# A change to a kernel

A Trainium2 kernel in raw Bass. Each change is traced through the code before it is run; then its result is given, and at the end why.

## The inputs

From the reference program:

~~~python
kernel_name = 'mk_recurrent_d1_jaxref_r8_88a42d'
~~~

The reference program's inputs, by name, type and shape:

~~~text
L0_attn_hidden_states: float32 [8, 512, 256]
L0_attn_Wq: float32 [256, 32, 64]
L0_attn_bq: float32 [32, 64]
L0_attn_Wk: float32 [256, 8, 64]
L0_attn_bk: float32 [8, 64]
L0_attn_Wv: float32 [256, 8, 64]
L0_attn_bv: float32 [8, 64]
L0_attn_Wo: float32 [32, 64, 256]
L0_attn_bo: float32 [256]
L0_attn_sinks: float32 [32]
L0_ffn_weight: float32 [256, 256]
L0_ffn_weight_scale: float32 []
L0_ffn_bias: float32 [256]
~~~

## The kernel

This version passes the check below. Parts that the changes do not touch are left out, as marked.

~~~python
from contextlib import ExitStack
import numpy as np
import concourse.bass as bass
import concourse.mybir as mybir
F32 = mybir.dt.float32
F32R = mybir.dt.float32r
BF16 = mybir.dt.bfloat16
U32 = mybir.dt.uint32
ALU = mybir.AluOpType
ACT = mybir.ActivationFunctionType
AX = mybir.AxisListType
P = 128
BATCH, SEQ, M = 8, 512, 256
HEADS, KV, D = 32, 8, 64
GROUP = HEADS // KV
TILES = SEQ // P
KT = M // P
HALF = D // 2
QUAD = P // HALF
# ... lines 20 to 28 left out
SCALE = D ** -0.25
# ... lines 30 to 43 left out
Q_IN = 16 * 2
# ... lines 45 to 50 left out
def upto(eng, sem, count):
    if count > 0:
        eng.wait_ge(sem, count)
# ... lines 54 to 61 left out
def real(step):
    return 0 <= step < STEPS
# ... lines 64 to 85 left out
def gated_window_attention(nc, x, w_all, b_q, b_k, b_v, w_o, b_o, sinks, w_ffn, w_scale, b_ffn, rope_cos, rope_sin,
# ... lines 87 to 90 left out
    with ExitStack() as ctx:
# ... lines 92 to 101 left out
        v_bias = sb("v_bias", [P, KV * D], F32)
        ffn_bias = sb("ffn_bias", [P, M], F32)
        out_bias = sb("out_bias", [P, M], F32)
        cos = sb("cos", [P, SEQ], F32)
        sin = sb("sin", [P, SEQ], F32)
# ... lines 107 to 113 left out
        x_res = sb("x_res", [P, TILES, M], F32)
        xq = sb("xq", [P, TILES, M], BF16)
        xT_hi = sb("xT_hi", [P, KT, SEQ], F32R)
        xT_lo = sb("xT_lo", [P, KT, SEQ], F32R)
        xqT = sb("xqT", [P, KT, SEQ], F32R)
# ... lines 119 to 133 left out
        q_even = sb("q_even", [P, SEQ], F32)
        ident_raw = q_even[:, 0:P]
        q_odd = sb("q_odd", [P, SEQ], F32)
        q_first = sb("q_first", [P, SEQ], F32)
        q_second = sb("q_second", [P, SEQ], F32)
        q_first_hi = sb("q_first_hi", [P, SEQ], F32)
        q_second_hi = sb("q_second_hi", [P, SEQ], F32)
        k_first = sb("k_first", [P, SEQ], F32)
        k_second = sb("k_second", [P, SEQ], F32)
        k_first_hi = sb("k_first_hi", [P, SEQ], F32)
        k_second_hi = sb("k_second_hi", [P, SEQ], F32)
        qT_full = sb("qT_full", [P, 2, GROUP, SEQ], F32R)
        qT_high = sb("qT_high", [P, 2, GROUP, SEQ], F32R)
        kT_high = sb("kT_high", [P, 3, SEQ], F32R)
        kT_low = sb("kT_low", [P, 3, SEQ], F32R)
        v = sb("v", [P, V_SLOTS, TILES, DV], F32)
        ones = v[0:1, V_SLOTS - 1, :, :].rearrange("p t d -> p (t d)")[:, 0:P]
        neg_parts = sb("neg_parts", [P, 2, 2, NR], F32R)
        junk = sb("junk", [P, 2, 3 * P], BF16)
        row_max = sb("row_max", [P, 2, 2, GROUP], F32)
# ... lines 154 to 159 stand in the diff
        oT_hi = sb("oT_hi", [P, 2, KT * P], F32R)
        oT_lo = sb("oT_lo", [P, 2, KT * P], F32R)
        def bank(name):
# ... lines 163 to 176 left out
        s_w_lo_done = sem("w_lo_done")
# ... lines 178 to 180 left out
        s_row_bn = sem("row_bn")
        s_row_stat = sem("row_stat")
# ... lines 183 to 185 left out
        s_row_done = sem("row_done")
# ... lines 187 to 204 left out
        s_ffn_exp = sem("ffn_exp")
# ... lines 206 to 218 left out
        s_odd_done = sem("odd_done")
        s_rope = sem("rope")
        s_first_hi = sem("first_hi")
        s_second_hi = sem("second_hi")
        s_first_lo = sem("first_lo")
        s_second_lo = sem("second_lo")
        s_qT_first_in = sem("qT_first_in")
        s_qT_second_in = sem("qT_second_in")
# ... lines 227 to 257 left out
        turns = [(k_bias[:, :], b_k), (cos[:, :], rope_cos), (sin[:, :], rope_sin), (q_bias[:, :], b_q)]
# ... lines 259 to 264 left out
        chunks += [(w_o[:, j * wide:(j + 1) * wide], wo_hi[:, j * wide:(j + 1) * wide],
                    wo_lo[:, j * wide:(j + 1) * wide]) for j in range(O_CHUNKS)]
        chunks.insert(FFN_CHUNK, (w_ffn, ffn_hi[:, :], ffn_lo[:, :]))
        spare = [prob_all[:, i * wide:(i + 1) * wide] for i in range(3)] + \
            [buf[:, :, :].rearrange("p t m -> p (t m)") for buf in (gate, x_res, ffn_e, x_late)]
        chunk_at_first = (0, 1, 2, 3, 6, 6, 2, 5, 6, 6, 4)
        x_at_first = (4, 0, 1, 3, 4, 3, 4)
        def raw(n):
            return spare[chunk_at_first[n]]
        def first_x(m):
            return spare[x_at_first[m - 1]].rearrange("p (t m) -> p t m", m=M)
        @block.sync
        def _(sp):
            def load_first_x(m):
                sp.dma_start(first_x(m), x_rows[m]).then_inc(first_x_in[m - 1], 16)
            def load_chunk(n):
                sp.dma_start(raw(n), chunks[n][0]).then_inc(chunk_in[n], 16)
            def keys_high_in(t):
                quad, r = t // QUAD, slice(t % QUAD, P, QUAD)
                sp.wait_ge(s_k_hi, 2 * quad + 2)
                upto(sp, s_score_pe, NB * (t - 2))
                upto(sp, s_kT_high_in, K_HIGH_IN * t)
                for row, part in ((0, k_first_hi), (HALF, k_second_hi), (D, k_first_hi), (D + HALF, k_second_hi)):
                    sp.dma_start(kT_high[row:row + HALF, t % 3, :].bitcast(F32), part[r, :]).then_inc(s_kT_high_in, 16)
            def keys_low_in(t):
                quad, r = t // QUAD, slice(t % QUAD, P, QUAD)
                sp.wait_ge(s_k_lo, 2 * quad + 2)
                upto(sp, s_score_pe, NB * (t - 2))
                upto(sp, s_kT_low_in, K_LOW_IN * t)
# ... lines 294 to 313 stand in the diff
                upto(sp, s_qT_high_in, 16 * b)
                sp.dma_start(qT_high[0:D, b % 2, :, :].bitcast(F32), qT_full[D:2 * D, b % 2, :, :].bitcast(F32)) \
                    .then_inc(s_qT_high_in, 16)
            def result(n, j):
                sp.wait_ge(s_fin_done, n * 2 + j + 1)
                sp.dma_start(out_t[n][:, 2 * j:2 * j + 2, :], x_res[:, 2 * j:2 * j + 2, :]).then_inc(s_out_put, 16)
            def step(it):
# ... lines 321 to 327 left out
                if real(t) and k == 2:
                    keys_high_in(t)
                    keys_low_in(t)
# ... lines 331 to 336 stand in the diff
                    load_first_x(6)
                if it == 1:
                    sp.wait_ge(s_row_done, 5)
                    load_first_x(7)
# ... lines 341 to 347 stand in the diff
                    keys_low_in(t)
                if k == 0 and n >= 1:
                    result(n - 1, 0)
# ... lines 351 to 357 left out
                if it == 2:
                    sp.wait_ge(s_row_done, 7)
                    load_chunk(10)
                if it == 6 or k == 4 and 1 <= n < BATCH:
# ... lines 362 to 365 left out
                    sp.dma_start(x_res[:, :, :], x_t[n]).then_inc(s_res_got, 16)
# ... lines 367 to 373 left out
            load_chunk(3)
            for dst, src in turns:
                sp.dma_start(dst, src).then_inc(s_turn_in, 16)
            load_first_x(1)
            for dst, src in consts:
                sp.dma_start(dst, src).then_inc(s_const_in, 16)
            sp.wait_ge(s_w_lo_done, 1)
            load_first_x(2)
            load_chunk(4)
            sp.wait_ge(s_late_lo_done, low_count(2))
            load_chunk(6)
            sp.wait_ge(s_w_lo_done, 2)
            load_first_x(3)
            load_chunk(FFN_CHUNK)
# ... lines 388 to 397 stand in the diff
            sp.wait_ge(s_out_put, 32 * BATCH)
        @block.gpsimd
        def _(pool):
# ... lines 401 to 412 left out
            def rstd_of(i):
                pool.wait_ge(s_ln_stat, i + 1)
                nc.gpsimd.tensor_tensor(rstd[:, :], moments[:, :, 1], eps_all[:, 0:TILES], ALU.add).then_inc(s_ln_eps, 1)
                pool.wait_ge(s_ln_eps, i + 1)
                nc.gpsimd.tensor_tensor(rstd[:, :], rstd[:, :], minus_half_all[:, 0:TILES], ALU.pow).then_inc(s_ln_rstd, 1)
            def rows_rstd(first, last):
                pool.wait_ge(s_row_stat, last)
                i = slice((first - 1) * TILES, last * TILES)
                nc.gpsimd.tensor_tensor(x_rstd[:, i], x_moments[:, i, 1], eps_all[:, i], ALU.add).then_inc(s_row_eps, 1)
                pool.wait_ge(s_row_eps, 2 if first > 1 else 1)
                nc.gpsimd.tensor_tensor(x_rstd[:, i], x_rstd[:, i], minus_half_all[:, i], ALU.pow) \
                    .then_inc(s_row_rstd, 1)
            def chunk_low(n):
                pool.wait_ge(s_w_hi_done, high_count(n))
                _, hi, lo = chunks[n]
# ... lines 428 to 447 stand in the diff
                    .then_inc(s_rope, 1)
                pool.wait_ge(s_rope, 5)
# ... lines 450 to 461 stand in the diff
                    .then_inc(s_k_summed, 1)
                nc.gpsimd.tensor_tensor(k_second[:, :], k_second[:, :], k_second_hi[:, :], ALU.add) \
                    .then_inc(s_k_summed, 1)
            def keys_low(quad):
                pool.wait_ge(s_k_hi, 2 * quad + 2)
                nc.gpsimd.tensor_tensor(k_first[:, :], k_first[:, :], k_first_hi[:, :], ALU.subtract) \
                    .then_inc(s_k_lo, 1)
                nc.gpsimd.tensor_tensor(k_second[:, :], k_second[:, :], k_second_hi[:, :], ALU.subtract) \
                    .then_inc(s_k_lo, 1)
            def finish(n, j):
                pool.wait_ge(s_gated, n * 2 + j + 1)
                pool.wait_ge(s_res_got, 16 * n + 16)
                nc.gpsimd.tensor_tensor(x_res[:, 2 * j:2 * j + 2, :], x_res[:, 2 * j:2 * j + 2, :],
                                        gate[:, 2 * j:2 * j + 2, :], ALU.add).then_inc(s_fin_done, 1)
            def cut(c, q):
                for n, k in enumerate(BLOCKS[q]):
# ... lines 478 to 481 left out
                    pr = prob[:, q % 2 * 3 + n, :].rearrange("p (h n) -> p h n", h=GROUP)
# ... lines 483 to 486 left out
            def step(it):
# ... lines 488 to 491 left out
                for q in range(TILES):
                    if (k, q) == (1, 2) and 1 <= n < BATCH - 1:
                        rstd_of(n + 1)
                    if it == 0 and q == 0:
                        chunk_low(4)
# ... lines 497 to 517 left out
                    if it == 0 and q == 0:
                        chunk_low(FFN_CHUNK)
                    if it == 0 and q == 3:
                        chunk_low(5)
# ... lines 522 to 525 left out
                    if it == 1 and q == 3:
                        chunk_low(8)
                    if it == 3 and q == 0:
                        chunk_low(9)
                    if it == 3 and q == 3:
                        chunk_low(10)
            rstd_of(0)
            chunk_low(2)
            chunk_low(3)
            keys_sum(0)
            first_sums()
# ... lines 537 to 548 stand in the diff
        def _(act):
            def chunk_high(n):
                act.wait_ge(chunk_in[n], 16)
                if n == FFN_CHUNK:
                    act.wait_ge(s_const_in, 16 * len(consts))
                    nc.scalar.activation(raw(n), raw(n), ACT.Copy, scale=scale_w[:, 0:1]).then_inc(s_w_scaled, 1)
                    act.wait_ge(s_w_scaled, 1)
                nc.scalar.activation(chunks[n][1], raw(n), ACT.Copy).then_inc(s_w_hi_done, 1)
            act.wait_ge(s_id_ready, 3)
            nc.scalar.activation(ident_b[:, :], ident_raw, ACT.Copy).then_inc(s_id_ready, 1)
            nc.scalar.activation(ident_r[:, :], ident_raw, ACT.Copy).then_inc(s_id_ready, 1)
            def x_high(m, k):
                act.wait_ge(s_xT_pe, m * KT + k + 1)
                nc.scalar.activation(xT_hi[:, k, :], ring[2 - k][:, :], ACT.Copy).then_inc(s_xT_hi_done, 1)
            def xq_turned(m, k):
                act.wait_ge(s_xqT_pe, m * KT + k + 1)
                nc.scalar.activation(xqT[:, k, :], ring[2 - k][:, :], ACT.Copy).then_inc(s_xqT_done, 1)
            def scale_x(m):
# ... lines 567 to 569 left out
                nc.scalar.activation(x_in[:, :, :], x_in[:, :, :], ACT.Copy, scale=inv_scale[:, 0:1]) \
                    .then_inc(s_x_scaled, 1)
            def ffn_exp(n, j):
                act.wait_ge(s_ffn_clamped, n * 2 + j + 1)
                e = ffn_e if n else ffn_e_first
                nc.scalar.activation(e[:, :, :], e[:, :, :], ACT.Exp, scale=-1.0) \
                    .then_inc(s_ffn_exp, 1)
            def exps(c, q, n):
                act.wait_ge(s_score_pe, NB * c + FIRST[q] + n + 1)
                nc.scalar.activation(prob[:, q % 2 * 3 + n, :], score[(FIRST[q] + n) % 2][:, :], ACT.Exp) \
                    .then_inc(s_exp_done, 1)
            def even_out(a):
                act.wait_ge(s_q_pe, 2 * a + 1)
                act.wait_ge(s_rope, 6 * (a - 1) + 2)
                nc.scalar.activation(q_even[:, :], (acc[1] if a == 2 else ring[1])[:, :], ACT.Identity,
                                     bias=q_bias[:, a % KV * 2:a % KV * 2 + 1]).then_inc(s_even_done, 1)
            def odd_out(a):
                act.wait_ge(s_q_pe, 2 * a + 2)
                upto(act, s_rope, 6 * a)
                nc.scalar.activation(q_odd[:, :], (acc[0] if a == 2 else ring[1])[:, :], ACT.Identity,
# ... lines 590 to 599 stand in the diff
                nc.scalar.activation(k_first_hi[:, :].bitcast(F32R), k_first[:, :], ACT.Copy).then_inc(s_k_hi, 1)
            def keys_second_high(quad):
                nc.scalar.activation(k_second_hi[:, :].bitcast(F32R), k_second[:, :], ACT.Copy).then_inc(s_k_hi, 1)
            def max_rows(s, pair):
                act.wait_ge(s_max_turned_pe, 2 * s + pair + 1)
                for h in range(GROUP):
                    last = nc.scalar.activation(qT_high[D:D + NR, s % 2, h, pair * 2 * P:(pair + 1) * 2 * P],
                                                ring[2][0:NR, 0:2 * P], ACT.Copy, scale=ident[0:NR, h:h + 1])
# ... lines 608 to 616 left out
            def negated(s, pair):
                act.wait_ge(s_max_done, TILES * GROUP * s + 2 * GROUP * (pair + 1))
                upto(act, s_max_turned_pe, 2 * s + pair - 1)
                nc.scalar.activation(neg_parts[:, pair, :, :], row_max[:, pair, :, :], ACT.Copy, scale=-1.0) \
                    .then_inc(s_neg_done, 1)
            def o_high(c, q):
                act.wait_ge(s_oT_pe, TILES * c + q + 1)
                nc.scalar.activation(oT_hi[:, q % 2, :], ring[2][:, 0:KT * P], ACT.Copy).then_inc(s_oT_hi_done, 1)
            def step(it):
# ... lines 626 to 628 left out
                for q in range(TILES):
                    other = chunk_at(n, k, q)
                    if it == 0 and q == 0:
                        act.wait_ge(s_late_lo_done, low_count(6))
                        act.wait_ge(s_row_done, 3)
# ... lines 634 to 644 left out
                    if q == 3 and it >= 0 and real(a):
                        second_high(a)
# ... lines 647 to 649 left out
                    if other is not None and other[0] == "xq":
# ... lines 651 to 654 left out
                    if q == 1 and real(it):
                        sinks_out(it, 1)
                    if q == 3 and real(b):
# ... lines 658 to 671 stand in the diff
                    if it == -1 and q == 0:
# ... lines 673 to 678 stand in the diff
                        chunk_high(8)
                    if it == 2 and q == 3:
                        chunk_high(9)
                    if it == 3 and q == 2:
# ... lines 683 to 690 stand in the diff
                        scale_x(n + 1)
            chunk_high(0)
            chunk_high(1)
# ... lines 694 to 699 left out
            first_high(0)
            second_high(0)
# ... lines 702 to 704 left out
        def _(dve):
# ... lines 706 to 708 left out
            def moments_of(i):
                upto(dve, s_xn_done, i)
# ... lines 711 to 715 left out
            def normalise(i, buf, tiles):
                dve.wait_ge(s_ln_rstd, i + 1)
                for t in tiles:
                    last = nc.vector.tensor_scalar(buf[:, t, :], buf[:, t, :], moments[:, t, 0:1], rstd[:, t:t + 1],
                                                   ALU.subtract, ALU.mult)
# ... lines 721 to 739 left out
            def survey_min(m):
                i = ROWS + (m - 1) * TILES
                nc.vector.tensor_reduce(x_ends[:, i:i + TILES], first_x(m), AX.X, ALU.min).then_inc(s_row_done, 1)
# ... lines 743 to 745 left out
            def widest():
                dve.wait_ge(s_row_rstd, 2)
                dve.wait_ge(s_row_done, BATCH - 1)
# ... lines 749 to 751 left out
                nc.vector.tensor_tensor(ends, ends, mean, ALU.subtract).then_inc(s_row_self, 1)
                dve.wait_ge(s_row_self, 2)
                nc.vector.tensor_tensor(ends, ends, rstds, ALU.mult).then_inc(s_row_self, 1)
# ... lines 755 to 757 left out
            def chunk_low(n):
                dve.wait_ge(s_w_hi_done, high_count(n))
                _, hi, lo = chunks[n]
                nc.vector.tensor_tensor(lo, raw(n), hi.bitcast(F32), ALU.subtract).then_inc(s_w_lo_done, 1)
# ... lines 762 to 771 left out
            def quantise(m, j):
                val, big = x_in[:, 2 * j:2 * j + 2, :], ffn_e[:, :, :]
                dve.wait_ge(s_quant_self, 6 * m + 3 * j + 2)
                nc.vector.tensor_tensor(val, val, big, ALU.add).then_inc(s_quant_self, 1)
            def quantised(m, j):
# ... lines 777 to 779 left out
                nc.vector.tensor_tensor(xq[:, 2 * j:2 * j + 2, :], val, big, ALU.subtract).then_inc(s_xq_done, 1)
            def x_low(m, k):
                dve.wait_ge(s_xT_hi_done, KT * m + k + 1)
                nc.vector.tensor_tensor(xT_lo[:, k, :], ring[2 - k][:, :], xT_hi[:, k, :].bitcast(F32),
                                        ALU.subtract).then_inc(s_xT_lo_done, 1)
            def ffn_bias_on(n, j):
                upto(dve, s_fin_done, (n - 1) * 2 + j + 1)
                dve.wait_ge(s_ffn_pe, n * 2 + j + 1)
                nc.vector.tensor_tensor(gate[:, 2 * j:2 * j + 2, :],
                                        ring[2][:, :].rearrange("p (t m) -> p t m", t=2),
                                        ffn_bias[:, :].rearrange("p (a m) -> p a m", a=1)
                                        .broadcast_to([P, 2, M]), ALU.add).then_inc(s_ffn_z, 1)
# ... lines 792 to 798 left out
            def ffn_one_more(n, j):
                dve.wait_ge(s_ffn_exp, n * 2 + j + 1)
                e = ffn_e if n else ffn_e_first
                nc.vector.tensor_scalar(e[:, :, :], e[:, :, :], 1.0, None, ALU.add).then_inc(s_ffn_sum, 1)
            def ffn_invert(n, j, part):
                if part == 0:
                    dve.wait_ge(s_ffn_sum, n * 2 + j + 1)
                e = (ffn_e if n else ffn_e_first)[:, part // 2, part % 2 * P:(part % 2 + 1) * P]
                nc.vector.reciprocal(e, e).then_inc(s_ffn_inverse, 1)
            def ffn_gate(n, j):
# ... lines 809 to 811 left out
                nc.vector.tensor_tensor(pair, pair, e[:, :, :], ALU.mult).then_inc(s_gate_done, 1)
            def gated(n, j):
# ... lines 814 to 820 left out
                nc.vector.tensor_tensor(sums, acc[j][:, :].rearrange("p (t m) -> p t m", t=2),
                                        out_bias[:, :].rearrange("p (a m) -> p a m", a=1).broadcast_to([P, 2, M]),
                                        ALU.add).then_inc(s_fin_read, 1)
                dve.wait_ge(s_fin_read, n * 2 + j + 1)
                nc.vector.tensor_tensor(pair, sums, pair, ALU.mult).then_inc(s_gated, 1)
# ... lines 826 to 838 left out
            def first_queries_turn(odd):
                dve.wait_ge(s_q_pe, odd + 1)
                parts = ((q_second_hi, sin), (q_odd, cos)) if odd else ((q_first, cos), (q_second, sin))
                for dst, turn in parts:
                    nc.vector.scalar_tensor_tensor(dst[:, :], score[odd][:, :], q_bias[:, odd:odd + 1], turn[:, :],
                                                   ALU.add, ALU.mult).then_inc(s_rope, 1)
            def values(m, t):
# ... lines 846 to 851 left out
                nc.vector.tensor_tensor(v[:, last, t, 0:D], bank[:, (KV - 1) * D:], v_bias[:, (KV - 1) * D:],
                                        ALU.add).then_inc(s_v_done, 1)
# ... lines 854 to 864 left out
            def normalised(c, q):
# ... lines 866 to 874 left out
                nc.vector.tensor_tensor(o_norm[:, :, :], pv[:, :, 0:D],
                                        rden[:, :].rearrange("p (h a) -> p h a", a=1).broadcast_to([P, GROUP, D]),
                                        ALU.mult).then_inc(s_norm_done, 1)
            def o_low(c, q):
                dve.wait_ge(s_oT_hi_done, TILES * c + q + 1)
                nc.vector.tensor_tensor(oT_lo[:, q % 2, :], ring[2][:, 0:KT * P], oT_hi[:, q % 2, :].bitcast(F32),
                                        ALU.subtract).then_inc(s_oT_lo_done, 1)
# ... lines 882 to 892 left out
            def beside(it, n, k, q):
# ... lines 894 to 898 left out
                if n == 0:
                    if it == 0:
                        if q == 0:
                            survey_spread(4)
                        elif q == 1:
                            survey_max(4)
                        elif q == 2:
# ... lines 906 to 908 left out
                    elif it == 1:
# ... lines 910 to 912 left out
                        elif q == 1:
                            survey_spread(6)
                        elif q == 2:
# ... lines 916 to 918 left out
                    elif it == 2:
                        if q == 0:
                            survey_spread(7)
                        elif q == 1:
                            survey_max(7)
                        elif q == 2:
# ... lines 925 to 927 left out
                    elif (k, q) == (3, 0):
                        largest()
                    elif (k, q) == (3, 1):
                        dve.wait_ge(s_late_lo_done, low_count(FFN_CHUNK))
                        exponents(0, 0)
                    elif (k, q) == (3, 2):
                        quantise(0, 0)
                        quantised(0, 0)
                    elif (k, q) == (3, 3):
                        exponents(0, 1)
                    elif (k, q) == (4, 0):
                        quantise(0, 1)
                    elif (k, q) == (4, 1):
                        quantised(0, 1)
                    elif (k, q) == (4, 3):
                        dve.wait_ge(s_x_got, 32)
                        statistics(x_in, range(TILES))
# ... lines 945 to 969 stand in the diff
                if (k, q) in ((1, 0), (1, 1)) and 1 <= n and m < BATCH:
                    if q == 0:
                        dve.wait_ge(s_x_got, 16 * (m + 1))
# ... lines 973 to 981 left out
                if 2 <= k <= 5 and 1 <= n < BATCH:
                    j, slot = k // 2 - 1, k % 2 * TILES + q
                    if slot == 2:
                        ffn_clamp(n, j)
                    elif slot == 3:
                        ffn_one_more(n, j)
                    elif slot == 4:
                        ffn_invert(n, j, 0)
                        ffn_invert(n, j, 1)
                    elif slot >= 6:
                        ffn_invert(n, j, slot - 4)
                if m < BATCH:
                    if (k, q) == (6, 2):
                        exponents(m, 0)
                    elif (k, q) == (6, 3):
                        quantise(m, 0)
                    elif (k, q) == (7, 0):
                        quantised(m, 0)
                        exponents(m, 1)
                    elif (k, q) == (7, 2):
                        quantise(m, 1)
                    elif (k, q) == (7, 3):
                        quantised(m, 1)
            def step(it):
                n, k = it // KV, it % KV
                b = it + 1
                for q in range(TILES):
# ... lines 1009 to 1011 left out
                    first = (k, q) == (KV - 1, 1) and it >= 0 and other is not None
                    if first:
# ... lines 1014 to 1019 left out
                    if other is not None and it >= 0 and not first:
                        if other[0] == "k":
                            keys_turn(other[1], other[2])
                        elif other[0] == "v":
# ... lines 1024 to 1046 left out
            nc.vector.memset(kT_low[D:D + 32, :, :].bitcast(F32), 1.0).then_inc(s_ones_ready, 1)
# ... lines 1048 to 1076 left out
        def _(pe):
# ... lines 1078 to 1087 left out
            def ffn(n, j):
# ... lines 1089 to 1091 left out
                for t in range(2):
                    tile = 2 * j + t
                    for k in range(KT):
                        for part in (ffn_hi, ffn_lo):
                            last = nc.tensor.matmul(ring[2][:, t * M:(t + 1) * M], xqT[:, k, tile * P:(tile + 1) * P],
                                                    part[:, k * M:(k + 1) * M], start=(k == 0 and part is ffn_hi),
                                                    stop=(k == KT - 1 and part is ffn_lo))
                last.then_inc(s_ffn_pe, 1)
            def project(col, done, bank):
# ... lines 1101 to 1105 left out
                last.then_inc(done, 1)
            def project_values(t, bank):
                products = [(xs, w, k) for k in range(KT)
                            for xs, w in ((xT_hi, w_hi), (xT_hi, w_lo), (xT_lo, w_hi))]
                for n, (xs, w, k) in enumerate(products):
                    last = nc.tensor.matmul(bank[:, :], xs[:, k, t * P:(t + 1) * P], w[:, k, W_V:W_V + KV * D],
                                            start=(n == 0), stop=(n == len(products) - 1))
                last.then_inc(s_v_pe, 1)
            def turn_over(count):
                for _ in range(count):
                    nc.tensor.matmul(score[0][:, :], ident_r[:, :], xT_hi[:, 0, :], start=True, stop=True)
            def warm(count):
                for _ in range(count):
                    nc.tensor.matmul(acc[1][:, 0:P], ident_r[:, :], ident_r[:, :], start=True, stop=True)
            def queries(a, odd):
                if a == 0:
                    pe.wait_ge(s_late_lo_done, low_count(3))
                elif a == 2:
                    if odd:
                        pe.wait_ge(s_v_done, 2)
                elif odd:
                    pe.wait_ge(s_even_done, a)
                else:
                    upto(pe, s_max_done, TILES * GROUP * (a - 1) - GROUP)
# ... lines 1130 to 1134 left out
            def turn_max(s, pair):
                pe.wait_ge(s_neg_done, 2 * s + pair + 1)
                upto(pe, s_max_rows_done, 2 * s + pair)
# ... lines 1138 to 1143 left out
            def score_rows(b, q, h, it, slot, order):
                if q == 0 and h == 0:
                    pe.wait_ge(s_qT_first_in, Q_IN * (b + 1))
                    pe.wait_ge(s_qT_second_in, Q_IN * (b + 1))
                    pe.wait_ge(s_kT_high_in, K_HIGH_IN * (b + 1))
                    if b == 0:
                        pe.wait_ge(s_k_turned, 4)
                if h == 1 and b == 0 and q == 0:
# ... lines 1152 to 1158 stand in the diff
                done = TILES * GROUP * b + GROUP * q
                if h == 0:
                    upto(pe, s_max_done, done - GROUP + heads_at(*back(it, slot, 1)).index(2) + 1)
                elif h == 1:
                    upto(pe, s_max_done, done)
                else:
                    pe.wait_ge(s_max_done, done + order.index(h - 2) + 1)
                k0, cols = window(q)
                nc.tensor.matmul(ring[h % 2][:, 0:cols], qT_full[:, b % 2, h, q * P:(q + 1) * P],
                                 kT_high[:, b % 3, k0 * P:k0 * P + cols], start=True, stop=True).then_inc(s_max_pe, 1)
            def ring1_read(other):
# ... lines 1170 to 1172 left out
                elif kind == "v":
                    pe.wait_ge(s_v_done, TILES * i + j + 1)
                elif kind == "x":
# ... lines 1176 to 1178 left out
            def scores(c, q, n):
# ... lines 1180 to 1183 left out
                if c == 0 and q == 0 and n < 2:
                    pe.wait_ge(s_rope, 5)
                if n == 0 and q % 2 == 0:
                    pe.wait_ge(s_max_rows_done, 2 * c + q // 2 + 1)
                upto(pe, s_exp_done, NB * c + blk - 1)
                nc.tensor.matmul(score[blk % 2][:, :], kT_high[:, c % 3, k * P:(k + 1) * P],
                                 qT_full[:, c % 2, :, q * P:(q + 1) * P], start=True, stop=False)
                nc.tensor.matmul(score[blk % 2][:, :], kT_low[0:D + NR, c % 3, k * P:(k + 1) * P],
                                 qT_high[0:D + NR, c % 2, :, q * P:(q + 1) * P], start=False, stop=True) \
                    .then_inc(s_score_pe, 1)
            def weigh(c, q, h):
                if h == 0:
# ... lines 1196 to 1199 left out
                    upto(pe, s_norm_done, TILES * c + q)
                slot = c % KV if c % KV < KV - 1 else KV - 1 + c // KV % 2
                for n, k in enumerate(BLOCKS[q]):
                    last = nc.tensor.matmul(pv[:, h, :], prob[:, q % 2 * 3 + n, h * P:(h + 1) * P],
                                            v[:, slot, k, :], start=(n == 0), stop=(n == len(BLOCKS[q]) - 1))
                if h == GROUP - 1:
                    last.then_inc(s_pv_pe, 1)
            def turn_o(c, q):
                pe.wait_ge(s_norm_done, TILES * c + q + 1)
                upto(pe, s_oT_lo_done, TILES * c + q)
# ... lines 1210 to 1212 left out
                                               ident[:, :])
                last.then_inc(s_oT_pe, 1)
            def out_project(c, q):
# ... lines 1216 to 1221 stand in the diff
                for k in range(KT):
                    for left, right in ((oT_hi, wo_hi), (oT_hi, wo_lo), (oT_lo, wo_hi)):
                        col = (c % KV * KT + k) * M
# ... lines 1225 to 1236 left out
            def other_chunk(other, b, q):
                kind, i, j = other
                upto(pe, s_max_done, TILES * GROUP * b + GROUP * q)
                if kind == "k":
                    project(W_K + (i % QUADS * 2 + j) * P, s_k_pe, ring[1])
                elif kind == "v":
                    project_values(j, ring[1])
                elif kind == "x":
# ... lines 1245 to 1247 left out
            def step(it):
                n, k = it // KV, it % KV
                b = it + 1
                for q in range(TILES):
# ... lines 1252 to 1257 left out
                    def row(h):
                        if real(r):
                            score_rows(r, tile, h, it, q, heads_at(it, q))
                            if it < 0:
                                turn_over(1)
# ... lines 1263 to 1313 left out
                    first = (k, q) == (KV - 1, 1) and it >= 0 and other is not None
                    if not first:
                        row(0)
# ... lines 1317 to 1320 left out
                    if it == -1 and q == 0:
# ... lines 1322 to 1325 left out
                        pe.wait_ge(s_rope, 5)
                        turn_over(8)
                    maxima_turn()
                    if heads_at(it, q)[1] == 2:
                        if it >= 0:
                            extra()
                        if first:
                            row(0)
                        weighed(0)
                        third()
                        row(2)
                        weighed(1)
                        row(1)
# ... lines 1339 to 1342 left out
                        if q == 3:
                            row(3)
                            weighed(3)
                        else:
                            weighed(3)
                            row(3)
                    else:
                        row(1)
# ... lines 1351 to 1354 left out
                        row(2)
                        weighed(1)
                        row(3)
# ... lines 1358 to 1363 stand in the diff
            pe.wait_ge(s_ones_ready, 1)
            warm(22)
            pe.wait_ge(s_xn_done, 1)
# ... lines 1367 to 1370 left out
            pe.wait_ge(s_w_lo_done, KT)
# ... lines 1372 to 1380 left out
def kernel(L0_attn_hidden_states, L0_attn_Wq, L0_attn_bq, L0_attn_Wk, L0_attn_bk, L0_attn_Wv, L0_attn_bv, L0_attn_Wo,
# ... lines 1382 to 1386 left out
    wq = host(L0_attn_Wq).reshape(KT, P, KV, GROUP, HALF, 2).transpose(0, 1, 2, 5, 4, 3).reshape(KT, P, KV * 2 * P)
    wk = host(L0_attn_Wk).reshape(KT, P, QUADS, QUAD, HALF, 2).transpose(0, 1, 2, 5, 4, 3) \
        .reshape(KT, P, QUADS * 2 * P)
    wv = host(L0_attn_Wv).reshape(KT, P, KV * D)
    w_all = np.concatenate([wk, wv, wq], axis=2)
    b_q = host(L0_attn_bq).reshape(KV, GROUP, HALF, 2).transpose(2, 1, 0, 3).reshape(P, KV * 2)
    b_k = host(L0_attn_bk).reshape(QUADS, QUAD, HALF, 2).transpose(2, 1, 0, 3).reshape(P, QUADS * 2)
    w_o = host(L0_attn_Wo).reshape(KV * KT, P, M).transpose(1, 0, 2).reshape(P, KV * KT * M)
    w_ffn = host(L0_ffn_weight).T.reshape(KT, P, M).transpose(1, 0, 2).reshape(P, KT * M)
    inv_freq = np.float32(1.0) / np.float32(WAVELENGTH) ** (np.arange(D // 2, dtype=np.float32) * np.float32(2.0) / D)
    freqs = np.arange(SEQ, dtype=np.float32)[:, None] * inv_freq.astype(np.float32)[None, :]
    cos = np.repeat((np.cos(freqs) * np.float32(SCALE)).T, QUAD, axis=0)
    sin = np.repeat((np.sin(freqs) * np.float32(SCALE)).T, QUAD, axis=0)
    arrays = {"x": host(L0_attn_hidden_states), "w_all": w_all, "b_q": b_q, "b_k": b_k,
              "b_v": host(L0_attn_bv).reshape(KV * D), "w_o": w_o, "b_o": host(L0_attn_bo),
              "sinks": host(L0_attn_sinks), "w_ffn": w_ffn, "w_scale": host(L0_ffn_weight_scale).reshape(1),
              "b_ffn": host(L0_ffn_bias), "rope_cos": cos.astype(np.float32), "rope_sin": sin.astype(np.float32)}
# ... lines 1404 to 1407 left out
    out = nc.dram_tensor("out", (BATCH, SEQ, M), F32, kind="ExternalOutput").ap()
# ... lines 1409 to 1411 left out
~~~

## The check

Each version is built for the chip and then run in the instruction-level simulator with its race detector on. The run must end, and the outputs must be finite and agree with the reference within bounds. A version can fail by a data race, a semaphore race, a deadlock, NaN or inf, wrong values, a read of memory that it has not written, or a refusal by the build. The simulator fills memory that was never written with NaN and refuses most reads of bytes that still belong to an earlier tile.

## Change 1, to the kernel above

~~~diff
--- before.py
+++ after.py
@@ -154,6 +154,12 @@
         sink_exp = sb("sink_exp", [P, 2, TILES, GROUP], F32)
         prob_all = sb("prob_all", [P, NP * GROUP * P], F32)
         prob = prob_all[:, :].rearrange("p (s n) -> p s n", s=NP)
+        first_parts = (q_first[:, :], q_second[:, :], q_first_hi[:, :], q_second_hi[:, :])
+        x_res_flat = x_res[:, :, :].rearrange("p t m -> p (t m)")
+        twin_parts = (x_res_flat[:, 0:SEQ], x_res_flat[:, SEQ:2 * SEQ], prob[:, 2, :],
+                      xq[:, :, :].rearrange("p t m -> p (t m)").bitcast(F32))
+        def q_parts(a):
+            return twin_parts if a == 1 else first_parts
         den = sb("den", [P, GROUP], F32)
         rden = sb("rden", [P, GROUP], F32)
         o_norm = sb("o_norm", [P, GROUP, D], F32)
@@ -294,20 +300,23 @@
                 for row, part in ((0, k_first), (HALF, k_second)):
                     sp.dma_start(kT_low[row:row + HALF, t % 3, :].bitcast(F32), part[r, :]).then_inc(s_kT_low_in, 16)
             def queries_in(a, second):
-                row, low, high, ready, done = (HALF, q_second, q_second_hi, s_second_lo, s_qT_second_in) if second else \
-                    (0, q_first, q_first_hi, s_first_lo, s_qT_first_in)
+                first, second_part, first_hi, second_hi = q_parts(a)
+                row, low, high, ready, done = (HALF, second_part, second_hi, s_second_lo, s_qT_second_in) if second else \
+                    (0, first, first_hi, s_first_lo, s_qT_first_in)
                 upto(sp, s_score_pe, NB * (a - 1))
                 sp.wait_ge(ready, a + 1)
                 upto(sp, done, Q_IN * a)
-                sp.dma_start(qT_full[row:row + HALF, a % 2, :, :].bitcast(F32), low[:, :]).then_inc(done, 16)
-                sp.dma_start(qT_full[D + row:D + row + HALF, a % 2, :, :].bitcast(F32), high[:, :]).then_inc(done, 16)
-            def first_queries_in():
-                for row, part, ready, done in ((D, q_first_hi, s_first_hi, s_qT_first_in),
-                                               (D + HALF, q_second_hi, s_second_hi, s_qT_second_in),
-                                               (0, q_first, s_first_lo, s_qT_first_in),
-                                               (HALF, q_second, s_second_lo, s_qT_second_in)):
-                    sp.wait_ge(ready, 1)
-                    sp.dma_start(qT_full[row:row + HALF, 0, :, :].bitcast(F32), part[:, :]).then_inc(done, 16)
+                sp.dma_start(qT_full[row:row + HALF, a % 2, :, :].bitcast(F32), low).then_inc(done, 16)
+                sp.dma_start(qT_full[D + row:D + row + HALF, a % 2, :, :].bitcast(F32), high).then_inc(done, 16)
+            def first_queries_in(a):
+                first, second, first_hi, second_hi = q_parts(a)
+                for row, part, ready, done in ((D, first_hi, s_first_hi, s_qT_first_in),
+                                               (D + HALF, second_hi, s_second_hi, s_qT_second_in),
+                                               (0, first, s_first_lo, s_qT_first_in),
+                                               (HALF, second, s_second_lo, s_qT_second_in)):
+                    sp.wait_ge(ready, a + 1)
+                    upto(sp, done, Q_IN * a)
+                    sp.dma_start(qT_full[row:row + HALF, a, :, :].bitcast(F32), part).then_inc(done, 16)
             def highs_in(b):
                 sp.wait_ge(s_qT_first_in, Q_IN * (b + 1))
                 sp.wait_ge(s_qT_second_in, Q_IN * (b + 1))
@@ -331,6 +340,7 @@
                 if real(t) and k == 6:
                     keys_high_in(t)
                 if it == 0:
+                    load_first_x(5)
                     sp.wait_ge(s_late_lo_done, low_count(4))
                     load_chunk(5)
                     sp.wait_ge(s_row_done, 4)
@@ -341,7 +351,9 @@
                 if it == 4:
                     sp.wait_ge(s_xq_done, 2)
                     sp.dma_start(x_in[:, :, :], x_t[1]).then_inc(s_x_got, 16)
-                if real(a):
+                if a == 1:
+                    first_queries_in(a)
+                elif real(a):
                     queries_in(a, False)
                     queries_in(a, True)
                 if real(t) and k == 6:
@@ -388,10 +400,8 @@
             sp.wait_ge(s_late_lo_done, low_count(3))
             load_first_x(4)
             keys_high_in(0)
-            first_queries_in()
+            first_queries_in(0)
             keys_low_in(0)
-            sp.wait_ge(s_row_done, 1)
-            load_first_x(5)
             step(-1)
             for it in range(STEPS + 1):
                 step(it)
@@ -428,20 +438,26 @@
                 nc.gpsimd.tensor_tensor(lo, raw(n), hi.bitcast(F32), ALU.subtract).then_inc(s_late_lo_done, 1)
             def turn_even(a):
                 pool.wait_ge(s_even_done, a)
-                upto(pool, s_qT_first_in, Q_IN * a)
-                upto(pool, s_qT_second_in, Q_IN * a)
-                nc.gpsimd.tensor_tensor(q_first[:, :], q_even[:, :], cos[:, :], ALU.mult).then_inc(s_rope, 1)
-                nc.gpsimd.tensor_tensor(q_second[:, :], q_even[:, :], sin[:, :], ALU.mult).then_inc(s_rope, 1)
+                if a == 1:
+                    pool.wait_ge(s_row_done, 1)
+                    pool.wait_ge(s_w_lo_done, KT)
+                else:
+                    pool.wait_ge(s_qT_first_in, Q_IN * a)
+                    pool.wait_ge(s_qT_second_in, Q_IN * a)
+                first, second, _, _ = q_parts(a)
+                nc.gpsimd.tensor_tensor(first, q_even[:, :], cos[:, :], ALU.mult).then_inc(s_rope, 1)
+                nc.gpsimd.tensor_tensor(second, q_even[:, :], sin[:, :], ALU.mult).then_inc(s_rope, 1)
             def turn_odd(a):
                 pool.wait_ge(s_odd_done, a)
-                nc.gpsimd.tensor_tensor(q_second_hi[:, :], q_odd[:, :], sin[:, :], ALU.mult).then_inc(s_rope, 1)
+                first, _, _, second_hi = q_parts(a)
+                nc.gpsimd.tensor_tensor(second_hi, q_odd[:, :], sin[:, :], ALU.mult).then_inc(s_rope, 1)
                 pool.wait_ge(s_rope, 6 * a + 3)
-                nc.gpsimd.tensor_tensor(q_first[:, :], q_first[:, :], q_second_hi[:, :], ALU.subtract) \
-                    .then_inc(s_rope, 1)
+                nc.gpsimd.tensor_tensor(first, first, second_hi, ALU.subtract).then_inc(s_rope, 1)
             def turn_rest(a):
                 nc.gpsimd.tensor_tensor(q_odd[:, :], q_odd[:, :], cos[:, :], ALU.mult).then_inc(s_rope, 1)
                 pool.wait_ge(s_rope, 6 * a + 5)
-                nc.gpsimd.tensor_tensor(q_second[:, :], q_second[:, :], q_odd[:, :], ALU.add).then_inc(s_rope, 1)
+                second = q_parts(a)[1]
+                nc.gpsimd.tensor_tensor(second, second, q_odd[:, :], ALU.add).then_inc(s_rope, 1)
             def first_sums():
                 pool.wait_ge(s_rope, 3)
                 nc.gpsimd.tensor_tensor(q_first[:, :], q_first[:, :], q_second_hi[:, :], ALU.subtract) \
@@ -450,12 +466,12 @@
                 nc.gpsimd.tensor_tensor(q_second[:, :], q_second[:, :], q_odd[:, :], ALU.add).then_inc(s_rope, 1)
             def first_low(a):
                 pool.wait_ge(s_first_hi, a + 1)
-                nc.gpsimd.tensor_tensor(q_first[:, :], q_first[:, :], q_first_hi[:, :], ALU.subtract) \
-                    .then_inc(s_first_lo, 1)
+                first, _, first_hi, _ = q_parts(a)
+                nc.gpsimd.tensor_tensor(first, first, first_hi, ALU.subtract).then_inc(s_first_lo, 1)
             def second_low(a):
                 pool.wait_ge(s_second_hi, a + 1)
-                nc.gpsimd.tensor_tensor(q_second[:, :], q_second[:, :], q_second_hi[:, :], ALU.subtract) \
-                    .then_inc(s_second_lo, 1)
+                _, second, _, second_hi = q_parts(a)
+                nc.gpsimd.tensor_tensor(second, second, second_hi, ALU.subtract).then_inc(s_second_lo, 1)
             def keys_sum(quad):
                 pool.wait_ge(s_k_turned, 4 * quad + 4)
                 nc.gpsimd.tensor_tensor(k_first[:, :], k_first[:, :], k_first_hi[:, :], ALU.subtract) \
@@ -537,12 +553,12 @@
             first_low(0)
             second_low(0)
             keys_low(0)
-            chunk_low(6)
             turn_even(1)
             turn_odd(1)
             turn_rest(1)
             first_low(1)
             second_low(1)
+            chunk_low(6)
             for it in range(STEPS + 1):
                 step(it)
         @block.scalar
@@ -590,10 +606,10 @@
                                      bias=q_bias[:, a % KV * 2 + 1:a % KV * 2 + 2]).then_inc(s_odd_done, 1)
             def first_high(a):
                 act.wait_ge(s_rope, 6 * a + (4 if a else 5))
-                nc.scalar.activation(q_first_hi[:, :].bitcast(F32R), q_first[:, :], ACT.Copy).then_inc(s_first_hi, 1)
+                nc.scalar.activation(q_parts(a)[2].bitcast(F32R), q_parts(a)[0], ACT.Copy).then_inc(s_first_hi, 1)
             def second_high(a):
                 act.wait_ge(s_rope, 6 * a + 6)
-                nc.scalar.activation(q_second_hi[:, :].bitcast(F32R), q_second[:, :], ACT.Copy) \
+                nc.scalar.activation(q_parts(a)[3].bitcast(F32R), q_parts(a)[1], ACT.Copy) \
                     .then_inc(s_second_hi, 1)
             def keys_first_high(quad):
                 act.wait_ge(s_k_summed, 2 * quad + 2)
@@ -658,14 +674,12 @@
                         sinks_out(b, 0)
                     if real(back(it, q, 2)[0]):
                         o_high(*back(it, q, 2))
-                    if q == (1 if it < 0 else 2) and real(a):
+                    if q == 2 and it >= 0 and real(a):
                         first_high(a)
                     if q == 0 and real(it):
                         negated(it, 1)
                     if q == 2 and real(b):
                         negated(b, 0)
-                    if it == -1 and q == 2:
-                        second_high(a)
                     if (k, q) in ((2, 0), (6, 2)) and quad < BATCH * QUADS:
                         keys_first_high(quad)
                         keys_second_high(quad)
@@ -673,6 +687,8 @@
                         chunk_high(6)
                         chunk_high(4)
                         chunk_high(FFN_CHUNK)
+                        first_high(a)
+                        second_high(a)
                     if it == 0 and q == 3:
                         chunk_high(5)
                     if it == 1 and q == 2:
@@ -683,8 +699,8 @@
                         chunk_high(10)
                     if it == 3 and q == 0:
                         scale_x(0)
-                    if it in (5, 6) and q == (1 if it == 5 else 3):
-                        ffn_exp(0, it - 5)
+                    if (it, q) in ((5, 2), (7, 1)):
+                        ffn_exp(0, it // 7)
                     if (k, q) in ((2, 2), (4, 2)) and 1 <= n < BATCH:
                         ffn_exp(n, k // 2 - 1)
                     if (k, q) == (6, 0) and 1 <= n + 1 < BATCH:
@@ -945,25 +961,24 @@
                         moments_of(1)
                     elif k == 5 and q < 2:
                         normalise(1, x_in, (2 * q, 2 * q + 1))
-                    if (k, q) == (5, 1):
+                    if (k, q) == (5, 2):
                         ffn_clamp(0, 0)
-                    elif (k, q) == (5, 2):
+                    elif (k, q) == (5, 3):
                         ffn_one_more(0, 0)
-                    elif (k, q) == (5, 3):
-                        ffn_invert(0, 0, 0)
-                    elif (k, q) in ((6, 0), (6, 1), (6, 2)):
-                        ffn_invert(0, 0, q + 1)
-                    elif (k, q) == (6, 3):
+                    elif k == 6:
+                        ffn_invert(0, 0, q)
+                    elif (k, q) == (7, 1):
                         ffn_gate(0, 0)
                         ffn_clamp(0, 1)
-                    elif (k, q) == (7, 1):
+                    elif (k, q) == (7, 2):
                         ffn_one_more(0, 1)
+                    elif (k, q) == (7, 3):
                         ffn_invert(0, 1, 0)
-                    elif k == 7 and q > 1:
-                        ffn_invert(0, 1, q - 1)
                 if it == KV and q == 0:
+                    ffn_invert(0, 1, 1)
+                    ffn_invert(0, 1, 2)
+                if it == KV and q == 1:
                     ffn_invert(0, 1, 3)
-                if it == KV and q == 1:
                     ffn_gate(0, 1)
                 if (k, q) in ((0, 2), (0, 3)) and n >= 1:
                     gated(n - 1, q - 2)
@@ -1152,7 +1167,7 @@
                     pe.wait_ge(s_odd_done, 1)
                 elif h == 1:
                     other = chunk_at(it // KV, it % KV, slot) if it >= 0 else None
-                    if slot == 0 and real(it + 2):
+                    if slot == 0 and it and real(it + 2):
                         pe.wait_ge(s_odd_done, it + 2)
                     elif other is not None:
                         ring1_read(other)
@@ -1216,6 +1231,8 @@
                 fresh = c % KV == 0 and q % 2 == 0
                 if c < KV and c % 2 == 0 and q == 0:
                     pe.wait_ge(s_late_lo_done, low_count(FFN_CHUNK + c // 2 if c else W_CHUNKS))
+                if c == 0 and q == 0:
+                    pe.wait_ge(s_odd_done, 2)
                 if fresh:
                     upto(pe, s_fin_read, (c // KV - 1) * 2 + q // 2 + 1)
                 pe.wait_ge(s_oT_lo_done, TILES * c + q + 1)
@@ -1358,6 +1375,8 @@
                         weighed(2)
                         heads_turn()
                         weighed(3)
+                        if it == -1 and q == 3:
+                            turn_over(6)
                     if real(c3[0]):
                         out_project(*c3)
             pe.wait_ge(s_id_ready, 5)
~~~

### Trace

1. Hunks in order.
- Aliases: for `a == 1` the four query parts become `x_res_flat[:, 0:SEQ]`, `x_res_flat[:, SEQ:2*SEQ]`, `prob[:, 2, :]` and `xq` viewed as F32.
- SP: `queries_in` and `first_queries_in(a)` take `q_parts(a)`. `load_first_x(5)` moves into step 0 and loses `s_row_done >= 1`. a = 1 uses the four-part order.
- Pool: the turn, low and sum code uses `q_parts(a)`. `turn_even(1)` waits on `s_row_done` 1 and `s_w_lo_done` KT instead of the `s_qT_*_in` semaphores. `chunk_low(6)` moves behind `second_low(1)`.
- ACT: `first_high(1)` and `second_high(1)` move to it = -1, q = 0 after three `chunk_high` calls. The batch 0 `ffn_exp` calls move.
- DVE: the batch 0 ffn slots move later.
- PE: the `s_odd_done` wait at slot 0 is skipped for it = 0, `out_project(0, 0)` gains `s_odd_done >= 2`, and `turn_over(6)` is added.

2. Shapes. `xq` holds 4*256 = 1024 bf16 = 2048 bytes = 512 F32 per partition. `x_res` holds 1024 F32, which is two halves of 512. `prob[:, 2, :]` is GROUP*P = 512 F32. Every part is [P, 512] in SBUF, so Pool, ACT and DMA may all touch it. No new allocation appears. Shapes close.

3. Which older tenants do the aliases have? `w_o` has KV*KT*M = 4096 columns. `FFN_CHUNK + c // 2 if c else W_CHUNKS` and the eleven entries of `chunk_at_first` fit W_CHUNKS = 6, FFN_CHUNK = 7 and four output chunks of `wide` = 1024 columns. `x_at_first = (4, 0, 1, 3, 4, 3, 4)` then puts x1 in `spare[4]` = `x_res`, x2 in `spare[0]` = prob columns 0..1023, x3 in `spare[1]` = prob columns 1024..2047, and x5 in `x_res`. `prob[:, 2, :]` is columns 1024..1535, the first half of x3's buffer. Before x3 that buffer held chunk 1 (`chunk_at_first[1]` = 1).

4. `x_res` before the twin writes. x1 is surveyed by DVE, and `survey_min(1)` raises `s_row_done` to 1. Pool waits `pool.wait_ge(s_row_done, 1)` before its first write of `first`. With x5 no longer loaded ahead of step(-1), x1 is the only tenant. This closes on that wait.

5. `x_res` after the twin use. Does `load_first_x(5)` in step 0 overwrite `x_res` while the query DMAs still read it? The Trainium skill's DMA page says that two DMAs through one queue are not ordered, so a wait is needed. `highs_in(b)` waits `s_qT_first_in` and `s_qT_second_in` for Q_IN*(b+1), which is 64 for b = 1 and covers all four DMAs. Whether it precedes the load in step 0 lies in lines 321 to 327, which are left out. No fault is charged here.

6. `prob[:, 2, :]` before the twin write. SP runs `sp.wait_ge(s_w_lo_done, 2)` then `load_first_x(3)`, a DMA into `spare[1]`. DVE then surveys it (spread, max, min), and the min raises `s_row_done` to 3. The new writer is ACT's `first_high(1)`: `nc.scalar.activation(q_parts(a)[2].bitcast(F32R), ...)`, at it = -1, q = 0. What orders it after x3's landing and after DVE's three reads?
- Its own wait is `s_rope >= 10`, from Pool's `turn_even(1)` and `turn_odd(1)`. Pool waited for `s_even_done` 1, `s_row_done` 1, `s_w_lo_done` 2 and `s_odd_done` 1.
- `s_w_lo_done >= 2` proves only that chunk 1 was read. The same value is what releases the DMA of x3 into these bytes.
- `s_row_done >= 1` covers x1 only.
- `s_even_done` and `s_odd_done` come from ACT after PE's `queries(1, .)`. The printed parts of those wait on `s_even_done`, with an `upto` of 16*0 - 4, which is no wait.
- The three preceding `chunk_high` calls wait on `chunk_in[6]`, `chunk_in[4]` and `chunk_in[7]`. Chunk 7 is issued after x3 on SP, and both loads have 128 partitions and run on the same 16 DMA engines, so chunk 7's full count covers x3's load too, but not DVE's reads.

7. Could DVE's program order supply the edge, with survey 3 ahead of some signal that ACT has seen? DVE's prologue, lines 1048 to 1076, is left out. The printed waits point the other way. ACT needs `act.wait_ge(s_row_done, 3)` at it = 0, q = 0, the guard before exponentials write prob slots in `spare[0]` and `spare[1]`. That guard comes a whole step after the new write. The former `sp.wait_ge(s_row_done, 1)` stood after `first_queries_in()`, which already depended on DVE's `s_rope` counts, so even survey 1 was not taken as implied by the query turns. Surveys 2 and 3 come later still, with survey 4 opening step 0. The write of x3's first half is thus unordered, by the printed lines, against the DVE reads.

8. `prob[:, 2, :]` after the twin use. `exps(0, 2, 2)` writes slot 2 again. It waits on `s_score_pe`, and PE reaches those scores after `score_rows` for b = 1, q = 0 waited on `s_qT_first_in >= 64`. This side closes.

9. `xq`. The printed writer for batch 0 is `quantised(0, 0)` at (3, 2), far behind the step -1 DMA. It closes on PE's b = 1 wait, followed by DVE's maxima.

10. Semaphores and cycles. For a = 1, `upto(sp, done, 32)` follows two increments of 16 from a = 0, and a = 1 adds two more to 64. Rope counts for a = 1 are 7..12, and the waits 9, 10, 11 and 12 match. Pool's `second_low(1)` needs `second_high(1)` on ACT, which needs rope 12 from `turn_rest(1)`, earlier on Pool. `chunk_low(6)` comes after them but still before `chunk_low(4)`, so the low order 2, 3, 6, 4 is kept. ACT reaches its `low_count(6)` wait only at step 0. No cycle is seen.

11. PE and ffn. `even_out(2)` and `odd_out(2)` read `acc`, not `ring[1]`, so the skipped wait moves to `out_project(0, 0)`, whose `s_odd_done >= 2` also covers the even read by ACT's order. ffn: clamp (5,2), exp (5,2), add (5,3), inverts (6,0..3), gate and clamp (7,1), exp (7,1), add (7,2), inverts (7,3), (8,0) and (8,1), gate at (8,1), then `gated(0, 1)` at (8,3). Counts stay four per half and in order.

12. Weighing. The one open place is ACT's early write of `prob[:, 2, :]`, which is x3's buffer, guarded by row count 1 and weight count 2 where count 3 marks the buffer free. A detector would see an unordered ACT write against the DVE survey before any output is compared. Only left-out lines, such as the hidden DVE prologue, could order it. The forecast is a data race.

Verdict before the run: it fails with a data race (chance of passing: 30 in 100).

### Result

The version failed with a data race.

~~~text
RaceCondition: Single-core race (core 0)
WRITE(prob_all) without proper synchronization with prior op READ(prob_all) which is DVE instruction #54, but this WRITE is only synchronized with DVE instructions through #35.
Prior Instruction I-8592 : DVE BNStats wait:S[row_stat]>=2 out=[dt.float32@stats_set:[[24, 128], [1, 6]]] in=[dt.float32@prob_all_set+1024:[[3072, 128], [1, 256]]]  update:S[row_bn]++1
Current Instruction I-4235 : ACT Activation wait:S[rope]>=10 out=[dt.float32r@prob_all_set+1024:[[3072, 128], [1, 512]]] in=[dt.float32@x_res_set:[[1024, 128], [1, 512]], 0, 1, 0] func=ActivationFunctionType.Copy  update:S[first_hi]++1
~~~

## Trying a fix

Steps 6 and 7 found it: ACT's `s_rope >= 10` write at `prob_all_set+1024`, synchronized through DVE #35, meets #54's `x3` read. Count 3 of `s_row_done` must precede it, late enough that `negated(0, 0)` stays ahead. Step 5's `load_first_x(5)` likewise receives its read-completion waits.

~~~diff
--- before.py
+++ after.py
@@ -341,4 +341,6 @@
                     keys_high_in(t)
                 if it == 0:
+                    sp.wait_ge(s_qT_first_in, 2 * Q_IN)
+                    sp.wait_ge(s_qT_second_in, 2 * Q_IN)
                     load_first_x(5)
                     sp.wait_ge(s_late_lo_done, low_count(4))
@@ -688,4 +690,6 @@
                         chunk_high(4)
                         chunk_high(FFN_CHUNK)
+                    if it == -1 and q == 3:
+                        act.wait_ge(s_row_done, 3)
                         first_high(a)
                         second_high(a)
~~~

`s_row_done >= 3` follows every survey read of x3 and therefore its load. ACT does its step -1 negation first, so a late survey cannot wait on that negation. The count 64 waits follow the four query DMAs already issued by SP and protect x_res. The remaining risk is a cycle through left-out SP and PE lines, or another hidden race; a pass is more likely than not. Chance of passing: 72 in 100.

The patched version passed the check.

The pass shows that the two hunks together meet the check; the patched version was not run on a chip. The `s_row_done` 3 wait cures the reported fault. Neither the move to q = 3 nor the two waits before `load_first_x(5)` was tested alone; both rest on guesses at left-out lines and may add more order than needed. The move gives up the early place at q = 0 that the change had chosen.

## Why change 1 failed

Before the change `first_high(1)` wrote `q_first_hi`, which is not in `spare` and holds no start-up data, so it needed no order with the surveys.

The rule is in the Trainium skill's overview: engines run independently, and unsynchronised access to the same memory is a real hazard. A new writer on another engine than the reader therefore has to be ordered, by its own waits or through those of other engines, after the last read of a borrowed buffer.

On a chip the survey of x3 could take query values for input rows and spoil the quantisation range. Not run.

The trace in hindsight. The forecast was right, and step 6 decided it. The result settles the doubt of step 7, whether the left-out DVE prologue orders survey 3 ahead of some signal ACT has seen: it does not. The message names the BNStats read, not the x3 DMA that step 6 also asked about. Step 5 puts the DMA rule too broadly: within one ring, that is one queue of one DMA engine, a later packet's write does come after an earlier packet's read. A DMA's packets may be spread over engines, across which nothing is ordered, so queue order alone may not protect `x_res`. Whether the reload was already ordered stays open: the patched version adds waits ahead of the `x_res` reload, so its pass does not tell whether left-out lines already ordered it. Step 8 leaned on `BLOCKS` and PE placement that are not printed.

To carry over. When a change puts a temporary into a buffer that start-up data borrows, find the last reader of every tenant of those bytes and check that the writing engine's waits or drains, directly or through other engines, order the write after that read, not only after the count that released the tenant's load.
